# A change to a kernel

A Trainium2 kernel in raw Bass. Each change is traced through the code before it is run; then its result is given, and at the end why.

## The inputs

From the reference program:

~~~python
kernel_name = 'mk_xattn_seq_d4_seqx_r8_4fb54e'
~~~

The reference program's inputs, by name, type and shape:

~~~text
x: float32 [16, 128, 256]
ctx_2048: float32 [16, 128, 256]
mask_BxS2_ik0: int32 [16, 128]
mask_1x1xSxS2_fc1: float32 [1, 1, 128, 128]
mask_Bx1xSxS2_ff1: float32 [16, 1, 128, 128]
L0_xattn_Wq: float32 [16, 128]
L0_xattn_bq: float32 [16]
L0_xattn_Wk: float32 [16, 128]
L0_xattn_bk: float32 [16]
L0_xattn_Wv: float32 [128, 128]
L0_xattn_bv: float32 [128]
L1_xattn_q_w: float32 [256, 256]
L1_xattn_q_b: float32 [256]
L1_xattn_kv_w: float32 [256, 512]
L1_xattn_kv_b: float32 [512]
L1_xattn_out_w: float32 [256, 256]
L1_xattn_out_b: float32 [256]
L1_xattn_postnorm_w: float32 [256]
L1_xattn_mlp_w1: float32 [256, 1024]
L1_xattn_mlp_b1: float32 [1024]
L1_xattn_mlp_w2: float32 [1024, 256]
L1_xattn_mlp_b2: float32 [256]
L2_xattn_ln1_scale: float32 [256]
L2_xattn_ln1_offset: float32 [256]
L2_xattn_wq1: float32 [256, 2048]
L2_xattn_bq1: float32 [2048]
L2_xattn_wk1: float32 [256, 2048]
L2_xattn_bk1: float32 [2048]
L2_xattn_wv1: float32 [256, 2048]
L2_xattn_bv1: float32 [2048]
L2_xattn_wo1: float32 [2048, 256]
L2_xattn_bo1: float32 [256]
L2_xattn_bias_k1: float32 [1, 1, 16, 128]
L2_xattn_bias_v1: float32 [1, 1, 16, 128]
L2_xattn_ln2_scale: float32 [256]
L2_xattn_ln2_offset: float32 [256]
L2_xattn_wq2: float32 [256, 2048]
L2_xattn_bq2: float32 [2048]
L2_xattn_wk2: float32 [256, 2048]
L2_xattn_bk2: float32 [2048]
L2_xattn_wv2: float32 [256, 2048]
L2_xattn_bv2: float32 [2048]
L2_xattn_wo2: float32 [2048, 256]
L2_xattn_bo2: float32 [256]
L2_xattn_bias_k2: float32 [1, 1, 16, 128]
L2_xattn_bias_v2: float32 [1, 1, 16, 128]
L2_xattn_ln_mlp_scale: float32 [256]
L2_xattn_ln_mlp_offset: float32 [256]
L2_xattn_w_fc1: float32 [256, 1024]
L2_xattn_b_fc1: float32 [1024]
L2_xattn_w_fc2: float32 [1024, 256]
L2_xattn_b_fc2: float32 [256]
L3_xattn_ln1_s: float32 [256]
L3_xattn_ln1_b: float32 [256]
L3_xattn_w_qkv: float32 [256, 768]
L3_xattn_b_qkv: float32 [768]
L3_xattn_w_ao: float32 [256, 256]
L3_xattn_b_ao: float32 [256]
L3_xattn_ln2_s: float32 [256]
L3_xattn_ln2_b: float32 [256]
L3_xattn_w_q: float32 [256, 256]
L3_xattn_b_q: float32 [256]
L3_xattn_w_kv: float32 [256, 512]
L3_xattn_b_kv: float32 [512]
L3_xattn_w_co: float32 [256, 256]
L3_xattn_b_co: float32 [256]
L3_xattn_ln3_s: float32 [256]
L3_xattn_ln3_b: float32 [256]
L3_xattn_w1: float32 [256, 1024]
L3_xattn_b1: float32 [1024]
L3_xattn_w2: float32 [1024, 256]
L3_xattn_b2: float32 [256]
~~~

## The kernel

This version passes the check below. Parts that the changes do not touch are left out, as marked.

~~~python
from contextlib import ExitStack
import concourse.bass as bass
from concourse import mybir
F32 = mybir.dt.float32
F32R = mybir.dt.float32r
I32 = mybir.dt.int32
ALU = mybir.AluOpType
ACT = mybir.ActivationFunctionType
AX = mybir.AxisListType
P = 128
B, S, D = 16, 128, 256
DC = D // P
GB = 4
G = B // GB
T = GB * S
# ... lines 16 to 19 left out
H2, K2 = 16, 128
HG = 4
F = 1024
FC = F // P
# ... lines 24 to 34 left out
class Slot:
    def __init__(self, t, full=None, empty=None):
        self.t, self.full, self.empty = t, full, empty
        self.taken, self.uses, self.fills, self.freed = False, 0, 0, None
class Use:
    def __init__(self, slot):
        self.slot, self.t, self.n, self.before = slot, slot.t, slot.uses, slot.freed
class Ring:
    def __init__(self, slots):
        self.slots, self.n = list(slots), 0
    def full(self):
        return all(s.taken for s in self.slots)
    def spare(self):
        return not self.full()
    def take(self):
        assert not self.full(), "the ring is too short"
        while self.slots[self.n % len(self.slots)].taken:
            self.n += 1
        slot = self.slots[self.n % len(self.slots)]
        self.n += 1
        use = Use(slot)
        slot.taken, slot.uses = True, slot.uses + 1
        return use
def interleave(main, side, rate):
    due = 0.0
    for _ in main:
        due += rate
        while due >= 1.0:
            due -= 1.0
            next(side, None)
    for _ in side:
        pass
def run(stages):
    while True:
        try:
            next(stages)
        except StopIteration as end:
            return end.value
def chain(*parts):
    for part in parts:
        yield from part
class Plan:
    def __init__(self, nc, ctx):
        self.nc, self.ctx = nc, ctx
        self.order, self.place, self.counts, self.sems, self.use, self.info = [], {}, {}, {}, {}, {}
# ... lines 80 to 86 left out
    def sem(self, name):
        if name not in self.sems:
            self.sems[name] = self.ctx.enter_context(self.nc.semaphore(name.replace(".", "_").replace(":", "_")))
        return self.sems[name]
    def done(self, name, *key):
        stage = name.split(".")[1].split(":")[0]
        return self.sem(name), self.place[(stage, *key)]
# ... lines 94 to 105 left out
    def bank(self, ring, *key):
        u = self.use[key] = ring.take()
        if key[0] not in ("acc", "side"):
# ... lines 109 to 112 left out
    def free(self, *key, by=None):
        slot = self.use[key].slot
        slot.taken, slot.freed = False, by
    def until(self, ring):
        for _ in range(1000):
# ... lines 118 to 120 left out
        raise AssertionError("two chains of stages wait for each other's buffers")
# ... lines 122 to 130 left out
def matmul_split(e, out, st, mv, start, stop, check=True):
    passes = [(st[0], mv[0]), (st[0], mv[1]), (st[1], mv[0])]
# ... lines 133 to 135 left out
PHASES = ("l0", "l1", "l2a", "l3")
class Kernel:
    def __init__(self, nc, ctx, a, out):
        self.nc, self.ctx, self.a, self.out = nc, ctx, a, out
        self.pl = Plan(nc, ctx)
        self.norms, self.mlps, self.outs, self.nas, self.wts = {}, {}, {}, {}, {}
        self.x_done, self.dma_n = [None] * G, {}
        self.last_norm, self.slack = {}, 0
    def sb(self, name, shape, dt=F32, scope=None):
        return (scope or self.ctx).enter_context(self.nc.sbuf_tensor(name, shape, dt))
    def ring(self, name, n, shape, dt=F32, scope=None):
        return Ring([Slot(self.sb(f"{name}{i}", shape, dt, scope)) for i in range(n)])
    def banks(self, *ids):
        return Ring([self.bank_slots[i] for i in ids])
    def cols(self, name):
        at = 0
        for n, c in COLUMNS.items():
# ... lines 153 to 159 left out
    def load_weight(self, name, src, engine, view=None):
        pl, w = self.pl, self.wts[name]
# ... lines 162 to 164 left out
        for c0 in range(0, c, cs):
# ... lines 166 to 168 left out
            i = self.staging.slots.index(pl.use["staging", name, c0].slot)
# ... lines 170 to 175 left out
    def norm(self, u, g, src, src_done, gain, shift, rms, eps, dst, after=None, split=True):
        pl = self.pl
        yield from pl.until(self.xn)
        pl.slot(self.xn, "xn", u)
        self.norms[u] = dict(split=split, g=g, src=src, src_done=src_done, gain=gain, shift=shift, rms=rms, eps=eps, dst=dst, st=self.st,
                             xn_stage=self.xn_stage, last=self.last_norm.get(id(self.st)))
        self.last_norm[id(self.st)] = u
# ... lines 183 to 191 left out
        if self.xn_stage == "act.norm_xa" and not rms:
# ... lines 193 to 195 left out
        for half in range(2):
            pl.emit(self.xn_stage.split(".")[1], u, half)
# ... lines 198 to 202 left out
            pl.slot(self.ntmp, "ntmp", u)
        yield
        yield from self.pause()
        for c in range(DC):
            yield from pl.until(self.tr)
            pl.bank(self.tr, "norm_tr", u, c)
            pl.emit("norm_tr", u, c)
            pl.free("norm_tr", u, c)
            yield
            if split:
                pl.emit("norm_split", u, c)
        pl.free("xn", u, by=("full", "norm_tr", u, DC - 1))
        if not split:
            yield from self.pause()
            return ("empty", "norm_tr", u, DC - 1)
# ... lines 218 to 223 stand in the diff
    def bias_rows(self, key, g, bias, *events):
        self.pl.emit("x_bias", key, g=g, bias=bias, events=events)
        return ("pool.x_bias", key)
    def x_add(self, key, g, src, *events, kind="side"):
        for i in range(2):
            self.pl.emit("x_add", key, i, g=g, src=(kind, src), events=events)
            if kind == "side":
                self.pl.free("side", src, i)
        return ("empty", kind, src, 1)
    def project_cols(self, p, w, off, src, src_done, bias, dst, dst_key):
        pl = self.pl
        for j in range(DC):
            yield from pl.until(self.misc)
            pl.bank(self.misc, "cols", p, j)
            pl.emit("cols", p, j, w=w, off=off, src=src, src_done=src_done, bias=bias, dst=dst, dst_key=dst_key)
# ... lines 239 to 241 left out
    def project_rows(self, p, w, off, src, src_done, dst_key):
        pl = self.pl
        for h in range(2):
            yield from pl.until(self.misc)
            pl.bank(self.misc, "rows", p, h)
# ... lines 247 to 250 left out
    def barrier(self, name):
        self.pl.emit("phase", name)
    def norm_tiles(self, name, scope):
        return dict(st=self.sb(name + "_st", [P, GB, 6], F32, scope), mv=self.sb(name + "_mv", [P, GB, 2], F32, scope),
                    rs=self.sb(name + "_rs", [P, 5, GB], F32, scope))
    def plan(self):
        nc, a, pl = self.nc, self.a, self.pl
        self.x_tok = self.sb("x_tok", [P, B, D])
        self.ctxT = self.sb("ctxT", [P, 2, DC, B * S], F32R)
        self.ident = self.sb("ident", [P, P])
        self.head_mask = self.sb("head_mask", [P, HPT])
        self.parity, self.spare_row = self.sb("parity", [P, 2]), self.sb("spare_row", [P, 2])
        self.ones2 = self.sb("ones2", [P, 2, 2 * DH])
        self.eps = self.sb("eps", [P, 2])
        self.columns = self.sb("columns", [P, sum(COLUMNS.values())])
        self.ps_four = self.ctx.enter_context(nc.psum_tensor("ps_four", [P, 4, 512], F32))
        tiles = [self.ps_four[:, i, :] for i in range(4)]
        tiles += [self.ctx.enter_context(nc.psum_tensor(f"ps_{i}", [P, 512], F32))[:] for i in range(4, 8)]
        self.bank_slots = [Slot(t, pl.sem(f"pe.bank_full:{i}"), pl.sem(f"any.bank_empty:{i}")) for i, t in enumerate(tiles)]
        self.four_slot = Slot(self.ps_four, pl.sem("pe.four_full"), pl.sem("any.four_empty"))
        pl.emit("const")
        for phase in (self.plan_l0_l1, self.plan_l2_attention, self.plan_l3):
            with ExitStack() as scope:
                phase(scope)
        for g in range(G):
            pl.emit("store", g, after=self.x_done[g])
    def plan_l0_l1(self, scope):
# ... lines 278 to 290 stand in the diff
        with ExitStack() as l0_scope:
# ... lines 292 to 298 stand in the diff
        self.ctx_tok = self.ring("ctx_tok", 2, [P, GB, D], F32, scope)
        self.l0 = {k: self.ring("l0_" + k, n, s, F32, scope) for k, n, s in (
            ("qk", 2, [D0, 2, D]), ("v", 4, [P, 2, P]), ("prob", 2, [P, 2, D]), ("probT", 2, [P, 2, D]),
            ("mx", 2, [P, 4, 2]))}
        scores, tr, acc, misc = self.banks(0, 1), self.banks(2, 3), self.banks(4, 5), self.banks(6, 7)
        def load_group(g):
            pl.slot(self.ctx_tok, "ctx_tok", g)
            pl.emit("load_group", g)
        def weights():
            for n, name in (("wq", "q_w"), ("wkv", None)):
                if name is not None:
                    yield from self.load_weight("l1_" + n, a["L1_xattn_" + name], "pool")
                    continue
                pl.slot(self.staging, "staging", "l1_wkv")
                i = self.staging.slots.index(pl.use["staging", "l1_wkv"].slot)
# ... lines 314 to 320 left out
        def project(b):
            pl.bank(misc, "l0_qk", b)
            pl.bank(misc, "l0_v", b)
# ... lines 324 to 338 left out
        def values(b):
            pl.bank(tr, "l0_tr", b)
            pl.slot(self.l0["probT"], "probT", b)
            pl.emit("l0_values", b)
            pl.free("l0_tr", b)
            pl.free("prob", b, by=("full", "l0_tr", b))
        def out(b):
# ... lines 346 to 350 left out
            self.x_done[b // GB] = ("empty", "l0_out", b)
        load_group(0)
        load_group(1)
        w = weights()
        for step in range(B + 3):
            for off, f in ((0, project), (1, score), (3, out), (2, values)):
                if 0 <= step - off < B:
                    f(step - off)
            if step % GB == GB - 1 and step // GB + 2 < G:
                load_group(step // GB + 2)
            if step > 0:
                next(w, None)
        run(w)
        pl.emit("l1_loads")
    def plan_l1(self, scope):
# ... lines 366 to 382 stand in the diff
        bk1, pw, b1 = (self.cols(n) for n in ("L1_kv_b_k", "L1_xattn_postnorm_w", "L1_xattn_mlp_b1"))
        pl.bank(self.misc, "l1_mask_cols")
        pl.bank(self.misc, "l1_out_bias")
        pl.emit("l1_const")
        pl.free("l1_mask_cols")
        pl.free("l1_out_bias")
        begun, ready = {}, {}
        def begin(g):
            t = ("l1", g)
            yield from pl.until(xs)
            pl.slot(xs, "xs", t)
            for c in range(DC):
                yield from pl.until(self.tr)
                pl.bank(self.tr, "l1_xT", g, c)
                pl.emit("l1_xT", g, c, x_done=self.x_done[g])
# ... lines 398 to 406 left out
            for i, (src, done) in enumerate(((("ctx", g), None), (("xs", t), xs_done))):
# ... lines 408 to 410 left out
            q_done = yield from self.project_cols(("l1_q", g), "l1_wq", 0, ("xs", t), xs_done, self.cols("L1_xattn_q_b"),
# ... lines 412 to 414 left out
            begun[g] = dict(xs_done=xs_done, q_done=q_done, k_done=k_done)
            yield
        def values(g):
            t = ("l1", g)
            for i, (src, done) in enumerate(((("ctx", g), None), (("xs", t), begun[g]["xs_done"]))):
                yield from pl.until(vv[i])
                pl.slot(vv[i], "vv", t, i)
                for h in range(2):
                    yield from pl.until(self.misc)
                    pl.bank(self.misc, "rows", ("l1_v", g, i), h)
                    pl.emit("rows2", ("l1_v", g, i), h, w="l1_wv", off=0, src=src, src_done=done, dst_key=("vv", t, i))
                    pl.free("rows", ("l1_v", g, i), h)
                    yield
            pl.free("xs", t, by=("full", "rows", ("l1_v", g, 1), 1))
            ready[g] = ("empty", "rows", ("l1_v", g, 1), 1)
        def heads(n):
# ... lines 431 to 434 left out
            if n % GB == GB - 1:
                pl.free("qT", ("l1", g), by=("pool.l1_heads", n))
        def maxima(n, j):
# ... lines 438 to 443 left out
            if j == 1 and n % GB == GB - 1:
                pl.free("kT", ("l1", g), by=("full", "four", n, "max", 1))
                pl.free("keys", g, by=("full", "four", n, "max", 1))
        def shifted(n):
            yield from pl.until(self.tr)
            pl.bank(self.tr, "shift", n)
# ... lines 450 to 462 left out
        def over_v(n, j):
            g, b = n // GB, n % GB
            if j == 0:
                pl.bank(over, "over", n)
                pl.slot(rec, "rec", n)
                if b == 0:
                    pl.slot(ao, "ao", ("l1", g))
            pl.emit("l1_over", n, j, v_done=ready[g])
            if j == 1:
                pl.emit("l1_ao", n)
                pl.free("over", n)
                pl.free("rec", n, by=("pool.l1_ao", n))
                for s in range(2):
                    pl.free("pt", n, s, by=("full", "over", n))
                    if b == GB - 1:
                        pl.free("vv", ("l1", g), s, by=("full", "over", n))
        def end(g):
            t = ("l1", g)
            while ("l1_over", g * GB + GB - 1, 1) not in pl.place:
                yield
            yield from pl.until(self.work)
            pl.slot(self.work, "ys", g)
            pl.emit("l1_y0", g, x_done=self.x_done[g])
            for h in range(2):
                yield from pl.until(self.side)
                pl.bank(self.side, "out32", t, h)
                pl.emit("out32", t, h, w=self.plain["out_w"], over=("pool.l1_ao", g * GB + GB - 1))
                pl.free("out32", t, h)
                yield
            pl.free("ao", t, by=("full", "out32", t, 1))
            xb = self.bias_rows(t, g, self.l1_b2, ("pool.l1_y0", g), ("full", "l1_xT", g, DC - 1))
            yield from pl.until(hs)
            pl.slot(hs, "hs", t)
            h_done = yield from self.norm(t, g, ("ys", g), ("empty", "out32", t, 1), pw, None, True, 1e-6, ("hs", t),
                                          lambda: pl.free("ys", g, by=(self.xn_stage, t, 1)), split=False)
            yield from self.mlp32(t, ("hs", t), h_done, self.plain["mlp_w1"], self.plain["mlp_w2"], b1, ACT.Gelu_apprx_tanh,
                                       ("sp.l1_plain", 48))
            self.x_done[g] = self.x_add(t, g, t, xb)
        run(begin(0))
        rest = chain(values(0), begin(1), *(chain(values(g), begin(g + 1) if g + 1 < G else iter(()), end(g - 1))
                                            for g in range(1, G)))
        due = 0.0
        def fill(n):
            nonlocal due
            due += L1_RATE[min(n, B - 1) // GB]
            while due >= 1.0:
                due -= 1.0
                next(rest, None)
        heads(0)
        for n in range(B + 2):
            if n < B:
                maxima(n, 0)
            if n >= 2:
                while (n - 2) // GB not in ready:
                    next(rest)
                over_v(n - 2, 0)
            fill(n)
            if n < B:
                maxima(n, 1)
            if n >= 2:
                over_v(n - 2, 1)
            fill(n)
            if 1 <= n <= B:
                probs(n - 1, 0)
            if n < B:
                run(shifted(n))
            fill(n)
            if 1 <= n <= B:
                probs(n - 1, 1)
            if n + 1 < B:
                while (n + 1) // GB not in begun:
                    next(rest)
# ... lines 535 to 541 stand in the diff
        for k in range(FC + 1):
            if k < FC:
                yield from pl.until(self.misc)
                pl.bank(self.misc, "up32", m, k)
                yield from pl.until(self.hid32)
                pl.slot(self.hid32, "hid32", m, k)
                pl.emit("up32", m, k)
                pl.free("up32", m, k)
                yield
            if k == FC - 1:
                pl.free(*hs, by=("full", "up32", m, k))
            if k == 1:
                for i in range(2):
                    yield from pl.until(self.side)
                    pl.bank(self.side, "side", m, i)
            if k > 0:
                pl.emit("mlp_down", m, k - 1)
                pl.free("hid32", m, k - 1, by=("pe.mlp_down", m, k - 1))
                yield
    def plan_l2_attention(self, scope):
# ... lines 562 to 581 stand in the diff
        tr_ring, pv_ring = self.banks(2), self.banks(3)
        self.l2_bo = [sb(f"l2_bo{i}", [P, D]) for i in (1, 2)]
        pl.emit("l2_loads")
        wslots, h_done = {}, {}
        self.l2_h, self.l2_w, self.l2_w_done = {}, {}, {}
        def load_weights(at, hg):
            got = wslots[at, hg] = set()
            for k in ("wv", "wk", "wq", "wo"):
                pl.slot(W[k], "l2w", k, at, hg)
                yield from pl.until(staging)
                pl.slot(staging, "l2_staging", k, at, hg)
                i = staging.slots.index(pl.use["l2_staging", k, at, hg].slot)
                pl.emit("l2_w_load", k, at, hg, landed=self.dma(f"sp.l2_staging{i}"), slot=i)
                for half in range(2):
                    yield
                    pl.emit("l2_w", k, at, hg, half)
                pl.free("l2_staging", k, at, hg, by=("pool.l2_w", k, at, hg, 1))
                got.add(k)
        def normalise(at, g):
            n = str(at + 1)
            u = ("l2a", at, g)
            pl.slot(hT[g], "hT", at, g)
            def add_bias():
                self.x_done[g] = self.bias_rows(u, g, self.l2_bo[at], (self.xn_stage, u, 1))
            h_done[at, g] = yield from self.norm(u, g, None, self.x_done[g], self.cols(f"L2_xattn_ln{n}_scale"),
                                                 self.cols(f"L2_xattn_ln{n}_offset"), False, 1e-5, ("hT", at, g), add_bias)
        weights_ahead, norms_ahead = [], []
        def advance(chains, n):
            for _ in range(n):
                while chains and next(chains[0], run) is run:
                    chains.pop(0)
        items = [(at, hg, g, h) for at in range(2) for hg in range(H2 // HG) for g in range(G) for h in range(HG)]
        self.items = items
        N = len(items)
        self.l2_x = {}
        def project(n, what):
            if what == "v":
                tgt, b = n - n % HG + HG, n % HG
                if tgt >= N:
                    return
                at, hg, g, _ = items[tgt]
                if b == 0:
                    pl.slot(V, "V", tgt)
                while "wv" not in wslots[at, hg]:
# ... lines 626 to 629 left out
                if b == GB - 1 and g == G - 1:
                    pl.free("l2w", "wv", at, hg, by=("full", "l2_v", tgt, b))
                return
            at, hg, g, h = items[n]
            while len(wslots[at, hg]) < 4:
                advance(weights_ahead, 1)
            while (at, g) not in h_done:
                advance(norms_ahead, 1)
            pl.bank(proj, "l2_" + what, n)
            pl.slot(QT if what == "q" else KT, "l2_" + what + "T", n)
            pl.emit("l2_" + what, n, h_done=h_done[at, g])
            pl.free("l2_" + what, n)
            if what == "q" and hg == H2 // HG - 1 and h == HG - 1:
                pl.free("hT", at, g, by=("full", "l2_q", n))
            if h == HG - 1 and g == G - 1:
                pl.free("l2w", "w" + what, at, hg, by=("full", "l2_" + what, n))
# ... lines 646 to 655 left out
        def normalise_rows(n):
            at, hg, g, h = items[n]
            pl.emit("l2_norm", n, pb_free=("full", "l2_pbT", at - 1, g) if at else None)
            pl.free("l2_mx", n, by=("pool.l2_norm:n", n))
        def transposes(n):
            pl.bank(tr_ring, "l2_tr", n)
            pl.slot(PT, "l2_probT", n)
# ... lines 663 to 665 left out
        def values(n):
            at, hg, g, h = items[n]
            pl.bank(pv_ring, "l2_values", n)
            pl.slot(AO, "l2_ao", n)
            pl.emit("l2_values", n)
            pl.free("l2_values", n)
            pl.free("l2_probT", n, by=("full", "l2_values", n))
            if h == HG - 1:
                pl.free("V", n - h, by=("full", "l2_values", n))
        def output(n):
            at, hg, g, h = items[n]
            last = hg == H2 // HG - 1
            if h == 0:
                for i in range(2):
                    pl.bank(acc, "side", ("l2", n), i)
# ... lines 681 to 684 left out
            if last and h == HG - 1:
                pl.bank(proj, "l2_pbT", at, g)
                pl.slot(pbT, "pbT", at, g)
                pl.emit("l2_pbT", at, g)
                pl.free("l2_pbT", at, g)
            pl.emit("l2_out", n)
            pl.free("l2_ao", n, by=("pe.l2_out", n))
            if g == G - 1 and h == HG - 1:
                pl.free("l2w", "wo", at, hg, by=("pe.l2_out", n))
            done = ("pe.l2_out", n)
            if last and h == HG - 1:
                pl.emit("l2_out_bias", at, g)
                pl.free("pbT", at, g, by=("pe.l2_out_bias", at, g))
                done = ("pe.l2_out_bias", at, g)
            if h == HG - 1:
                self.x_done[g] = self.x_add(("l2", n - h), g, ("l2", n - h), done, self.x_done[g])
                if last and at == 0:
                    norms_ahead.append(normalise(1, g))
            nxt = (at, hg + 1) if not last else (at + 1, 0)
# ... lines 704 to 713 stand in the diff
            if step < N:
                project(step, "q")
            if 1 <= step <= N:
                normalise_rows(step - 1)
            if 2 <= step <= N + 1:
                values(step - 2)
            advance(weights_ahead, 1)
            advance(norms_ahead, 4 if step < 12 else 2)
            if step < N:
                project(step, "k")
            project(step - 2, "v")
            if 2 <= step <= N + 1:
                output(step - 2)
            if 1 <= step <= N:
                transposes(step - 1)
        self.barrier("l3")
    def plan_l3(self, scope):
        pl, a = self.pl, self.a
        self.phase, self.xn_stage = "l3", "act.norm_xa"
        sb = lambda n, s, dt=F32: self.sb(n, s, dt, scope)
# ... lines 734 to 736 left out
        self.l2m_b2 = sb("l2m_b2", [P, D])
        self.l3_rows = {n: sb("l3_" + n, [P, D]) for n in ("b_ao", "b_co", "b2")}
        self.mask1, self.l3_qb = sb("l3_mask1", [P, 2, S]), sb("l3_qb", [P, 2, 2, DC])
        W = self.l3_w = {n: sb("l3_" + n, [P, k, m]) for n, k, m in (
            ("w_qkv", DC, 3 * D), ("w_ao", DC, D), ("w_q", DC, D), ("w_co", DC, D), ("w1", DC, F), ("w2", FC, D))}
        self.wts["l3_w_kv"] = dict(t=sb("l3_w_kv", [P, 2, DC, 2 * D], F32R))
        self.work = self.xn = self.staging = self.ring("l3_work", 2, [P, GB * D], F32, scope)
# ... lines 744 to 746 left out
        self.st = self.norm_tiles("l3", scope)
        MS = self.ring("l3_mask2_", 2, [P, 2, GB, S], F32, scope)
        hsr = self.ring("l3_hs", 2, [P, DC * T], F32, scope)
# ... lines 750 to 753 left out
        ao = self.ring("l3_ao", 2, [P, DC, GB, S], F32, scope)
        self.hid32 = self.ring("l3_hid", 3, [P, T], F32, scope)
        self.l3_vv = [x.t for x in vv.slots]
        four, over = Ring([self.four_slot]), self.banks(4, 5, 6, 7)
        self.tr = self.misc = self.side = self.banks(*range(8))
# ... lines 759 to 762 left out
        def normalised(i, g, bias):
            u = ("l3n", i, g)
            yield from pl.until(hsr)
            pl.slot(hsr, "hs", u)
            def add_bias():
                self.x_done[g] = self.bias_rows(u, g, self.l3_rows[bias], (self.xn_stage, u, 1),
                                                ("empty", "l3_out_bias", 1))
            return (yield from self.norm(u, g, None, self.x_done[g], cols[f"ln{i}_s"], cols[f"ln{i}_b"], False, 1e-5,
                                         ("hs", u), add_bias, split=False))
        def plain_cols(kind, g, what, w, off, hs, hd, dst):
            for j in range(DC):
                yield from pl.until(self.misc)
                pl.bank(self.misc, "cols", (kind, g, what), j)
                pl.emit("l3_" + what, kind, g, j, w=w, off=off, hs=hs, hs_done=hd, dst=dst)
# ... lines 777 to 779 left out
        def begin(g):
# ... lines 781 to 784 left out
            kd = yield from plain_cols("a", g, "keys", W["w_qkv"], D, ("hs", u), hd, ("kT", t))
            yield from pl.until(qp)
            pl.slot(qp, "qp", t)
            qd = yield from plain_cols("a", g, "queries", W["w_qkv"], 0, ("hs", u), hd, ("qp", t))
            begun[t] = dict(k_done=kd, q_done=qd, hs_done=hd)
        def middle(g):
# ... lines 791 to 793 left out
            i = MS.slots.index(pl.use["mask2", g].slot)
# ... lines 795 to 803 left out
            qd = yield from plain_cols("b", g, "queries", W["w_q"], 0, ("hs", u), hd, ("qp", t))
            pl.free("hs", u, by=("full", "cols", ("b", g, "queries"), DC - 1))
            begun[t] = dict(k_done=kd, q_done=qd)
        def output(kind, g, w):
            n, t = self.units.index((kind, g, GB - 1)), ("l3" + kind, g)
            while ("l3_over", n, 1) not in pl.place:
                yield
            for h in range(2):
                yield from pl.until(self.side)
                pl.bank(self.side, "out32", t, h)
                pl.emit("out32", t, h, w=W[w], over=("pool.l3_ao", n))
                pl.free("out32", t, h)
                yield
            pl.free("ao", t, by=("full", "out32", t, 1))
            self.x_done[g] = self.x_add(t, g, t, self.x_done[g], kind="out32")
            yield
        def values(kind, g):
            u, t = ("l3n", 1, g), (kind, g)
            yield from pl.until(vv)
            pl.slot(vv, "vv", t)
            for h in range(2):
                yield from pl.until(self.misc)
                pl.bank(self.misc, "rows", ("l3v", *t), h)
                if kind == "a":
                    pl.emit("l3_values", g, h, hs=("hs", u), hs_done=begun[t]["hs_done"], dst=("vv", t))
                else:
                    pl.emit("rows2", ("l3v", *t), h, w="l3_w_kv", off=D, src=("ctx", g), src_done=None, dst_key=("vv", t))
                pl.free("rows", ("l3v", *t), h)
                yield
            if kind == "a":
                pl.free("hs", u, by=("full", "rows", ("l3v", *t), 1))
            ready[t] = ("empty", "rows", ("l3v", *t), 1)
        def norm2(g):
            t = ("l2m", g)
            yield from pl.until(hsr)
            pl.slot(hsr, "hs", t)
            def add_bias():
                self.x_done[g] = self.bias_rows(t, g, self.l2m_b2, (self.xn_stage, t, 1))
            h_done[t] = yield from self.norm(t, g, None, self.x_done[g], self.cols("L2_xattn_ln_mlp_scale"),
                                             self.cols("L2_xattn_ln_mlp_offset"), False, 1e-5, ("hs", t), add_bias, split=False)
# ... lines 844 to 907 left out
        self.tr = self.misc = self.side = over
# ... lines 909 to 938 left out
        self.tr = self.misc = self.side = self.banks(*range(8))
# ... lines 940 to 958 left out
    def sync_program(self, e):
        pl, a, q = self.pl, self.a, Queue(e)
# ... lines 961 to 1032 left out
        stages = dict(const=const, l0_loads=l0_loads, l1_loads=l1_loads, load_group=load_group, w_kv_load=w_kv_load,
# ... lines 1034 to 1040 left out
        q.wait_ge(sem("sp.store"), 16 * G)
        e.nop()
    def gpsimd_program(self, e):
        pl, q = self.pl, Queue(e)
# ... lines 1045 to 1084 left out
        def w_pool(name, c0):
            f = pl.info["w_pool", name, c0]
            t = self.wts[name]["t"]
            st = use["staging", name, c0].t[:, 0:f["m"] * f["n"]].rearrange("p (c n) -> p c n", c=f["m"])
            hi, lo = (t[:, s, c0:c0 + f["m"], :] for s in (0, 1))
            q.wait_ge(*pl.event(f["landed"]))
            e.tensor_scalar(hi, st, 1.0, 1.0, ALU.mult, ALU.mult).then_inc(sem("pool.w_pool:hi"), 1)
            q.wait_ge(*pl.done("pool.w_pool:hi", name, c0))
            e.tensor_tensor(lo, st, f32(hi), ALU.subtract).then_inc(sem("pool.w_pool"), 1)
        def w_kv(i):
            st = use["staging", "l1_wkv"].t[:].rearrange("p (c n s) -> p c n s", c=DC, s=2)[:, :, :, i]
            hi, lo = self.wkv[:, i, 0], self.wkv[:, i, 1]
            q.wait_ge(*pl.event(pl.info["w_kv_load",]["landed"]))
            e.tensor_scalar(hi, st, 1.0, 1.0, ALU.mult, ALU.mult).then_inc(sem("pool.w_kv:hi"), 1)
            q.wait_ge(*pl.done("pool.w_kv:hi", i))
            e.tensor_tensor(lo, st, f32(hi), ALU.subtract).then_inc(sem("pool.w_kv"), 1)
        def l2_w(k, at, hg, half):
# ... lines 1102 to 1104 left out
            st = u[:].rearrange("p (c n) -> p c n", c=c)[:, cs]
# ... lines 1106 to 1108 left out
            e.tensor_scalar(hi, st, 1.0, 1.0, ALU.mult, ALU.mult).then_inc(sem("pool.l2_w:hi"), 1)
            q.wait_ge(*pl.done("pool.l2_w:hi", k, at, hg, half))
            e.tensor_tensor(lo, st, f32(hi), ALU.subtract).then_inc(sem("pool.l2_w"), 1)
# ... lines 1112 to 1139 left out
        def l1_ao(n):
            ao, rec = use["ao", ("l1", n // GB)].t[:, :, n % GB, :], use["rec", n].t
            q.wait_ge(*pl.event(("empty", "over", n)))
            q.wait_ge(*pl.done("act.l1_ao", n))
            e.tensor_tensor(ao, ao, rec[:].rearrange("p (j t) -> p j t", j=2), ALU.mult).then_inc(sem("pool.l1_ao"), 1)
        def l3_ao(n):
            kind, g, b = self.units[n]
            ao, rec = use["ao", ("l3" + kind, g)].t[:, :, b, :], use["den", n].t
            q.wait_ge(*pl.event(("empty", "over", "l3", n)))
            q.wait_ge(*pl.done("act.l3_ao", n))
            e.tensor_tensor(ao, ao, rec[:].rearrange("p (j t) -> p j t", j=2), ALU.mult).then_inc(sem("pool.l3_ao"), 1)
        def l1_y0(g):
            ys, u = use["ys", g].t[:].rearrange("p (b d) -> p b d", b=GB), use["ys", g]
            q.wait_ge(*pl.event(pl.info["l1_y0", g]["x_done"]))
# ... lines 1154 to 1176 left out
        stages = dict(const=const, l0_scores=l0_scores, w_pool=w_pool, w_kv=w_kv, l2_w=l2_w, x_bias=x_bias, l3_const=l3_const, l3_scores=l3_scores, l1_ao=l1_ao, l3_ao=l3_ao, l1_const=l1_const,
# ... lines 1178 to 1182 left out
    def scalar_program(self, e):
        pl, q = self.pl, Queue(e)
# ... lines 1185 to 1209 left out
        def l1_xT(g, c):
            bk, xs = use["l1_xT", g, c], use["xs", ("l1", g)]
            q.wait_ge(*pl.event(("full", "l1_xT", g, c)))
            q.wait_ge(*pl.event(xs.before))
            e.activation(xs.t[:, 0, c, :], bk.t, ACT.Copy).then_inc(sem("act.l1_xT"), 1)
# ... lines 1215 to 1231 left out
        def norm_xa(u, half):
            nm = self.norms[u]
            rs, xn = nm["st"]["rs"], use["xn", u]
            if half == 0:
# ... lines 1236 to 1238 left out
                q.wait_ge(*pl.event(xn.before))
# ... lines 1240 to 1243 left out
        def norm_tr(u, c):
            nm, bk = self.norms[u], use["norm_tr", u, c]
            tmp = use["ntmp", u] if nm["split"] else use[nm["dst"]]
            q.wait_ge(*pl.event(("full", "norm_tr", u, c)))
# ... lines 1248 to 1269 left out
        def up32(m, k):
            f, bk, hid = self.mlps[m], use["up32", m, k], use["hid32", m, k]
            q.wait_ge(*pl.event(("full", "up32", m, k)))
            q.wait_ge(*pl.event(hid.before))
            table(f["func"])
            e.activation(hid.t[:], bk.t, f["func"], bias=f["b1"][:, k:k + 1]).then_inc(bk.slot.empty, 1)
# ... lines 1276 to 1309 left out
        def ao(stage, bk, rec, ao, b, place):
# ... lines 1311 to 1313 left out
            q.wait_ge(*pl.event(ao.before))
            e.activation(ao.t[:, :, b, :], bk.t[:, 0:2 * S].rearrange("p (j t) -> p j t", j=2), ACT.Copy).then_inc(bk.slot.empty, 1)
            q.wait_ge(sem(f"act.{stage}:l"), place)
            e.activation(rec.t[:], rec.t[:], ACT.Exp, scale=-1.0).then_inc(sem(f"act.{stage}"), 1)
        def l1_ao(n):
# ... lines 1319 to 1338 left out
        def l2_scores(n):
            pr, mx = use["l2_prob", n], use["l2_mx", n].t
            banks = [use["l2_scores", n, i] for i in range(2)]
# ... lines 1342 to 1345 left out
            for b in range(GB):
                ins = e.activation(pr.t[:, b, 0:S + 1], banks[b // 2].t[:, (b % 2) * (S + 2):(b % 2) * (S + 2) + S + 1],
                                   ACT.Exp, bias=mx[:, 1, b:b + 1], scale=float(K2) ** -0.5, accum_out=mx[:, 2, b:b + 1])
                if b % 2:
                    ins.then_inc(banks[b // 2].slot.empty, 1)
        def l2_values(n):
            at, hg, g, h = self.items[n]
            bk, ao, hd = use["l2_values", n], use["l2_ao", n], hg * HG + h
            q.wait_ge(*pl.event(("full", "l2_values", n)))
            q.wait_ge(*pl.event(ao.before))
            e.activation(ao.t[:, 0, :], bk.t, ACT.Identity, bias=self.cols(f"L2_xattn_bv{at + 1}")[:, hd:hd + 1]).then_inc(
                sem("act.l2_values"), 1)
        def l2_pbT(at, g):
            bk, pt = use["l2_pbT", at, g], use["pbT", at, g]
            q.wait_ge(*pl.event(("full", "l2_pbT", at, g)))
            q.wait_ge(*pl.event(pt.before))
            e.activation(pt.t[:].rearrange("h b t -> h (b t)"), bk.t[0:H2, :], ACT.Copy).then_inc(bk.slot.empty, 1)
        stages = dict(const=const, l0_project=l0_project, l0_scores=l0_scores, l1_xT=l1_xT, norm_rstd=norm_rstd, norm_xa=norm_xa,
                      norm_tr=norm_tr, cols=cols, l1_probs=l1_probs, up32=up32, l3_keys=l3_keys, l3_queries=l3_queries, l3_probs=l3_probs, l3_shift=l3_shift, l1_ao=l1_ao, l3_ao=l3_ao,
# ... lines 1365 to 1370 left out
    def vector_program(self, e):
        pl, q = self.pl, Queue(e)
# ... lines 1373 to 1380 left out
        def l1_const():
# ... lines 1382 to 1390 left out
            e.tensor_tensor(self.l1_ob[:], self.l1_ob[:], bk.t[:, 0:D], ALU.add).then_inc(bk.slot.empty, 1)
# ... lines 1392 to 1452 left out
        def w_dve(name, c0):
            f = pl.info["w_dve", name, c0]
            t = self.wts[name]["t"]
            st = use["staging", name, c0].t[:, 0:f["m"] * f["n"]].rearrange("p (c n) -> p c n", c=f["m"])
            hi, lo = (t[:, s, c0:c0 + f["m"], :] for s in (0, 1))
            q.wait_ge(*pl.event(f["landed"]))
            e.tensor_copy(hi, st).then_inc(sem("dve.w_dve:hi"), 1)
            q.wait_ge(*pl.done("dve.w_dve:hi", name, c0))
            e.tensor_tensor(lo, st, f32(hi), ALU.subtract).then_inc(sem("dve.w_dve"), 1)
        def l1_xT(g, c):
            bk, xs = use["l1_xT", g, c], use["xs", ("l1", g)].t
            q.wait_ge(*pl.done("act.l1_xT", g, c))
            e.tensor_tensor(xs[:, 1, c, :], bk.t, f32(xs[:, 0, c, :]), ALU.subtract).then_inc(bk.slot.empty, 1)
        def l1_key_mask(g):
            mi, ky = use["mask_i", g].t, use["keys", g]
            q.wait_ge(sem("sp.l1_mask"), 16 * pl.place["l1_mask_load", g])
# ... lines 1469 to 1478 left out
        def norm_stats(u, half):
            nm = self.norms[u]
            st = nm["st"]["st"]
# ... lines 1482 to 1487 left out
        def norm_var(u):
            nm = self.norms[u]
            st, mv, rs = (nm["st"][k] for k in ("st", "mv", "rs"))
            q.wait_ge(*pl.done("dve.norm_stats", u, 1))
            if nm["last"] is not None:
                q.wait_ge(*pl.done("act.norm_rstd", nm["last"]))
# ... lines 1494 to 1510 left out
        def norm_xn(u, half):
            nm = self.norms[u]
            mv, rs = nm["st"]["mv"], nm["st"]["rs"]
            xn = use["xn", u]
            if half == 0:
                q.wait_ge(*pl.done("act.norm_rstd", u))
                q.wait_ge(*pl.event(xn.before))
# ... lines 1518 to 1524 left out
        def norm_split(u, c):
# ... lines 1526 to 1528 left out
            q.wait_ge(*pl.event(("empty", "norm_tr", u, c)))
# ... lines 1530 to 1534 left out
        def x_add(key, i):
# ... lines 1536 to 1543 left out
            elif src in self.mlps:
                q.wait_ge(*pl.done("pe.mlp_down", src, FC - 1))
# ... lines 1546 to 1598 left out
        def l2_scores(n):
# ... lines 1600 to 1608 left out
            e.tensor_scalar(mx.t[:, 1, :], mx.t[:, 0, :], -(float(K2) ** -0.5), None, ALU.mult).then_inc(
# ... lines 1610 to 1620 left out
        def l2_values(n):
            at, hg, g, h = self.items[n]
            bk, ao, hd = use["l2_values", n], use["l2_ao", n].t, hg * HG + h
            q.wait_ge(*pl.done("act.l2_values", n))
            e.scalar_tensor_tensor(out=ao[:, 1, :], in0=bk.t, scalar=self.cols(f"L2_xattn_bv{at + 1}")[:, hd:hd + 1],
                                   in1=f32(ao[:, 0, :]), op0=ALU.add, op1=ALU.subtract).then_inc(bk.slot.empty, 1)
        def l2_bw(at, hg):
            bk, n = use["l2_bw", at, hg], str(at + 1)
            if hg == 0:
# ... lines 1630 to 1632 left out
                if at:
                    q.wait_ge(*pl.event(("full", "l2_bw", at - 1, H2 // HG - 1)))
                    q.wait_ge(*pl.done("pe.l2_out_bias", at - 1, G - 1))
# ... lines 1636 to 1641 left out
            if hg == 0:
                e.tensor_copy(self.BW[:], bk.t[0:H2, 0:D]).then_inc(bk.slot.empty, 1)
            else:
                q.wait_ge(*pl.event(("empty", "l2_bw", at, hg - 1)))
                e.tensor_tensor(self.BW[:], self.BW[:], bk.t[0:H2, 0:D], ALU.add).then_inc(bk.slot.empty, 1)
        self.rms = 0
        stages = dict(const=const, l1_const=l1_const, rows2=rows2, l1_max=l1_max, l1_shift=l1_shift,
# ... lines 1649 to 1657 left out
    def tensor_program(self, e):
        pl, q = self.pl, Queue(e)
# ... lines 1660 to 1710 left out
        def l1_xT(g, c):
            q.wait_ge(*pl.event(pl.info["l1_xT", g, c]["x_done"]))
# ... lines 1713 to 1785 left out
        def out32(t, h):
            f, ao = pl.info["out32", t, h], use["ao", t].t
            wo = f["w"]
# ... lines 1789 to 1795 left out
        def up32(m, k):
            f = self.mlps[m]
            w1 = f["w1"]
            hs = use[f["hs"]].t[:].rearrange("p (c t) -> p c t", c=DC)
# ... lines 1800 to 1805 left out
        def norm_tr(u, c):
            xn = use["xn", u].t[:].rearrange("p (b d) -> p b d", b=GB)
            q.wait_ge(*pl.done(self.norms[u]["xn_stage"], u, 1))
# ... lines 1809 to 1812 left out
        def mlp_down(m, k):
            f, hid = self.mlps[m], use["hid32", m, k].t
            q.wait_ge(*pl.event(("empty", "up32", m, k)))
            banks = [fill("side", m, i) for i in range(2)]
# ... lines 1817 to 1849 left out
        def plain_cols(f, key):
            hs = use[f["hs"]].t[:].rearrange("p (c t) -> p c t", c=DC)
# ... lines 1852 to 1861 left out
        def l3_values(g, h):
            f = pl.info["l3_values", g, h]
            hs, w = use[f["hs"]].t[:].rearrange("p (c t) -> p c t", c=DC), self.l3_w["w_qkv"]
# ... lines 1865 to 1913 left out
        def l2_v(tgt, b):
            at, hg, g, _ = self.items[tgt]
# ... lines 1916 to 1922 left out
        def l2_q(n):
            at, hg, g, h = self.items[n]
            w, hT = weights_ready("wq", at, hg), use["hT", at, g].t
# ... lines 1926 to 1977 left out
        def l2_pbT(at, g):
# ... lines 1979 to 1984 left out
        def l2_out(n):
            at, hg, g, h = self.items[n]
            last, ao, w = hg == H2 // HG - 1, use["l2_ao", n].t, weights_ready("wo", at, hg)
            q.wait_ge(*pl.event(("empty", "l2_values", n)))
            banks = [fill("side", ("l2", n - h), i) for i in range(2)]
# ... lines 1990 to 1994 left out
        def l2_out_bias(at, g):
            n = self.items.index((at, H2 // HG - 1, g, 0))
            pt = use["pbT", at, g].t
            q.wait_ge(*pl.event(("empty", "l2_pbT", at, g)))
            q.wait_ge(*pl.event(("empty", "l2_bw", at, H2 // HG - 1)))
# ... lines 2000 to 2004 left out
        stages = dict(const=const, four_taken=four_taken, four_given=four_given, l1_const=l1_const, l1_max=l1_max,
# ... lines 2006 to 2047 left out
~~~

## The check

Each version is built for the chip and then run in the instruction-level simulator with its race detector on. The run must end, and the outputs must be finite and agree with the reference within bounds. A version can fail by a data race, a semaphore race, a deadlock, NaN or inf, wrong values, a read of memory that it has not written, or a refusal by the build. The simulator fills memory that was never written with NaN and refuses most reads of bytes that still belong to an earlier tile.

## Change 1, to the kernel above

~~~diff
--- before.py
+++ after.py
@@ -218,6 +218,19 @@
         pl.free("ntmp", u, by=("dve.norm_split", u, DC - 1))
         yield
         return ("dve.norm_split", u, DC - 1)
+    def within(self, stages, tr, work, st, xn_stage):
+        while True:
+            here = self.tr, self.misc, self.side, self.work, self.xn, self.st, self.xn_stage
+            self.tr = self.misc = self.side = tr
+            self.work = self.xn = work
+            self.st, self.xn_stage = st, xn_stage
+            try:
+                next(stages)
+            except StopIteration:
+                return
+            finally:
+                self.tr, self.misc, self.side, self.work, self.xn, self.st, self.xn_stage = here
+            yield
     def pause(self):
         for _ in range(self.slack):
             yield
@@ -278,13 +291,16 @@
         pl, a = self.pl, self.a
         self.phase = "l01"
         sb = lambda n, s, dt=F32: self.sb(n, s, dt, scope)
+        self.plain = {n: sb("l1_" + n, [P, k, m]) for n, k, m in (("out_w", DC, D), ("mlp_w1", DC, F), ("mlp_w2", FC, D))}
+        self.l1_ob, self.l1_b2 = sb("l1_ob", [P, D]), sb("l1_b2", [P, D])
+        self.l1_end = dict(work=self.ring("l1_work", 2, [P, GB * D], F32, scope), hs=self.ring("l1_hs", 1, [P, DC * T], F32, scope),
+                           ao=self.ring("l1_ao", 2, [P, DC, GB, S], F32, scope), hid=self.ring("l1_hid", 3, [P, T], F32, scope),
+                           st=self.norm_tiles("l1", scope))
         self.wqT, self.wkT, self.wvT = (sb(n, [P, m]) for n, m in (("wqT", D0), ("wkT", D0), ("wvT", P)))
         self.bq0, self.bk0, self.bv0 = sb("bq0", [D0, 1]), sb("bk0", [D0, 1]), sb("bv0", [P, 1])
         self.wts["l1_wq"] = dict(t=sb("l1_wq", [P, 2, DC, D], F32R))
-        self.plain = {n: sb("l1_" + n, [P, k, m]) for n, k, m in (("out_w", DC, D), ("mlp_w1", DC, F), ("mlp_w2", FC, D))}
         self.wkv = sb("l1_wkv", [P, 2, 2, DC, D], F32R)
         self.wts["l1_wk"], self.wts["l1_wv"] = dict(t=self.wkv[:, 0]), dict(t=self.wkv[:, 1])
-        self.l1_ob, self.l1_b2 = sb("l1_ob", [P, D]), sb("l1_b2", [P, D])
         self.mask_rows, self.mask_f, self.mask_cols = sb("mask_rows", [B, S], I32), sb("mask_f", [B, S]), sb("mask_cols", [P, B])
         self.ones = sb("ones_rows", [P, P], F32R)
         pl.emit("l0_loads")
@@ -292,7 +308,6 @@
             self.plan_l0(l0_scope)
         self.barrier("l1")
         self.plan_l1(scope)
-        self.barrier("l2a")
     def plan_l0(self, scope):
         pl, a = self.pl, self.a
         self.staging, self.staging_name = self.ring("staging", 2, [P, 1024], F32, scope), "staging"
@@ -366,17 +381,15 @@
         pl = self.pl
         self.phase, self.xn_stage = "l1", "act.norm_xa"
         sb = lambda n, s, dt=F32: self.sb(n, s, dt, scope)
-        self.work = self.xn = self.ring("l1_work", 2, [P, GB * D], F32, scope)
-        self.st = self.norm_tiles("l1", scope)
-        xs, hs = self.ring("l1_xs", 1, [P, 2, DC, T], F32R, scope), self.ring("l1_hs", 1, [P, DC * T], F32, scope)
+        self.work = self.xn = self.l1_end["work"]
+        self.st, hs, ao, self.hid32 = (self.l1_end[k] for k in ("st", "hs", "ao", "hid"))
+        xs = self.ring("l1_xs", 1, [P, 2, DC, T], F32R, scope)
         qT, kT = self.ring("l1_qT", 2, [P, DC, GB, S], F32, scope), self.ring("l1_kT", 2, [P, DC, GB, 2, S], F32, scope)
         qp, kp = self.ring("l1_qp", 2, [P, DC, 2, S], F32, scope), self.ring("l1_kp", 2, [P, DC, 2, 2 * S], F32, scope)
         mt, qa = self.ring("l1_mt", 2, [P, 4 * S], F32, scope), self.ring("l1_qa", 2, [P, 4, S], F32, scope)
         pt, rec = self.ring("l1_pt", 2, [P, 4, 4 * S], F32, scope), self.ring("l1_rec", 2, [P, 2 * S], F32, scope)
-        ao = self.ring("l1_ao", 2, [P, DC, GB, S], F32, scope)
         vv = [self.ring(f"l1_vv{i}", 1, [P, GB, 2, D], F32, scope) for i in range(2)]
         mask_i, keys = self.ring("l1_mask_i", 1, [P, GB, S], I32, scope), self.ring("l1_keys", 1, [P, GB, S], F32R, scope)
-        self.hid32 = self.ring("l1_hid", 3, [P, T], F32, scope)
         self.mt, self.vv = [x.t for x in mt.slots], [x.slots[0].t for x in vv]
         four, over = Ring([self.four_slot]), self.banks(4)
         self.tr = self.misc = self.side = self.banks(5, 6, 7)
@@ -535,7 +548,11 @@
                 heads(n + 1)
             fill(n)
         run(rest)
-        run(end(G - 1))
+        last = end(G - 1)
+        for _ in range(2):
+            next(last)
+        self.barrier("l2a")
+        self.l1_last = self.within(last, self.banks(0, 1, 4, 5), self.work, self.st, self.xn_stage)
     def mlp32(self, m, hs, hs_done, w1, w2, b1, func, landed):
         pl = self.pl
         self.mlps[m] = dict(hs=hs, hs_done=hs_done, w1=w1, w2=w2, b1=b1, func=func, landed=landed)
@@ -562,20 +579,20 @@
         pl, a = self.pl, self.a
         self.phase, self.xn_stage = "l2a", "dve.norm_xn"
         sb = lambda n, s, dt=F32: self.sb(n, s, dt, scope)
-        hT = [Ring([Slot(sb(f"l2_hT{g}", [P, 2, DC, T], F32R))]) for g in range(G)]
-        W = {k: self.ring("l2_" + k, 2, [P, 2, DC, HG * K2], F32R, scope) for k in ("wq", "wk", "wv")}
-        W["wo"] = self.ring("l2_wo", 2, [P, 2, HG, D], F32R, scope)
+        shapes = {**{k: [P, 2, DC, HG * K2] for k in ("wq", "wk", "wv")}, "wo": [P, 2, HG, D]}
+        second = {k: Slot(sb(f"l2_{k}1", s, F32R)) for k, s in shapes.items()}
+        PT, AO = self.ring("l2_probT", 1, [P, T], F32, scope), self.ring("l2_ao", 1, [P, 2, T], F32R, scope)
+        pbT = self.ring("l2_pbT", 1, [H2, GB, S], F32, scope)
+        hT = [Ring([Slot(sb(f"l2_hT{g}", [P, 2, DC, T], F32R))]) for g in (3, 2, 1, 0)][::-1]
+        W = {k: Ring([Slot(sb(f"l2_{k}0", s, F32R)), second[k]]) for k, s in shapes.items()}
         staging = self.ring("l2_staging", 3, [P, DC * HG * K2], F32, scope)
         self.xn = self.ntmp = self.staging = staging
         V = self.ring("l2_V", 2, [P, GB, HG * K2], F32, scope)
         QT = self.ring("l2_qT", 2, [P, T], F32, scope)
         KT = self.ring("l2_kT", 2, [P, GB, S + 2], F32, scope)
         PR = self.ring("l2_prob", 2, [P, GB, S + 2], F32, scope)
-        PT = self.ring("l2_probT", 1, [P, T], F32, scope)
-        AO = self.ring("l2_ao", 1, [P, 2, T], F32R, scope)
         MX = self.ring("l2_mx", 2, [P, 4, GB], F32, scope)
         self.pb = sb("l2_pb", [P, B, H2])
-        pbT = self.ring("l2_pbT", 1, [H2, GB, S], F32, scope)
         self.BW, self.dv, self.dsel = sb("l2_bw", [H2, D]), sb("l2_dv", [P, H2]), sb("l2_dsel", [P, H2, H2])
         self.st = self.norm_tiles("l2a", scope)
         self.tr, acc, proj, score_ring = self.banks(2, 3), self.banks(4, 5), self.banks(6, 7), self.banks(0, 1)
@@ -704,10 +721,16 @@
             if g == 1 and h == 0 and nxt[0] < 2 and nxt not in wslots:
                 wslots[nxt] = set()
                 weights_ahead.append(load_weights(*nxt))
-        interleave(load_weights(0, 0), normalise(0, 0), 1.5)
-        norms_ahead += [normalise(0, g) for g in range(1, G)]
+        def until_norm(stages):
+            while ("norm_tr", ("l1", G - 1), DC - 1) not in pl.place:
+                yield next(stages, None)
+        interleave(until_norm(self.l1_last), chain(load_weights(0, 0), normalise(0, 0)), 2.5)
         for n in range(-HG, -2):
             project(n, "v")
+        interleave(self.l1_last, chain(normalise(0, 1), normalise(0, 2)), 1.4)
+        for slot in (*second.values(), *PT.slots, *AO.slots, *pbT.slots):
+            slot.freed = self.x_done[G - 1]
+        norms_ahead.append(normalise(0, G - 1))
         for step in range(N + 3):
             if 1 <= step <= N:
                 scores(step - 1)
~~~

### Trace

1. Hunks in order.
- `within` is new: it swaps `tr, misc, side, work, xn, st, xn_stage` around each `next`.
- `plan_l0_l1` allocates `plain`, `l1_ob`, `l1_b2` and `l1_end` (work, hs, ao, hid, st) first. Its trailing `barrier("l2a")` goes.
- `plan_l1` takes these tiles from `l1_end`.
- At its end, `end(G - 1)` is advanced twice, the barrier is emitted, and the rest is wrapped for banks 0, 1, 4, 5.
- `plan_l2_attention` allocates the second weight slots, PT, AO, pbT and hT3 first.
- The L2 opening interleaves `l1_last` with weights and norms, then sets `slot.freed`.

2. The L1 tiles allocated first, most of them still live after the barrier, in bytes per partition from the scope base.
- `out_w` 2048, `mlp_w1` 8192, `mlp_w2` 8192: 18432.
- `l1_ob` and `l1_b2`, 1024 each: 20480.
- work 2 x 4096: 28672. hs 4096: 32768.
- ao 2 x 4096: 40960. hid 3 x 2048: 47104.
- st 96 + 32 + 80 = 208: 47312.

3. L2 tiles from the same base.
- Second wq, wk, wv, each 2\*2\*512\*4 = 8192: 24576. wo 2\*4\*256\*4 = 8192: 32768.
- PT 2048: 34816. AO 4096: 38912. pbT 2048: 40960.
- hT3 8192: 49152.

So hT3 ends above 47312 and hT2 begins at 49152. Small padding of the three st tiles does not fill the 1840 bytes between. The reversed comprehension leaves `hT[0]` as g = 0 and `hT[3]` at the lowest address. Every other L2 tile, including W slot 0, staging, V, `l2_bo` and the L2 st, lies above the live L1 tiles.

4. Do L0 tiles still fit, now that 26832 bytes (work, hs, ao, hid, st) are live during L0? Persistent tiles come to about 51 KiB, of which `x_tok` is 16384 and `ctxT` 32768. The L1 common tiles come to about 35 KiB and `l1_end` to 26. Staging, ctx_tok, qk, v, prob and probT add about 32. Some tiles are not printed, but the sum of about 145 KiB is far from 208. The L1 and L2 phases hold the same set of tiles as before, in another order.

5. What runs before the barrier? `run(rest)` has exhausted `end(2)` and all values. For `end(3)`, `("l1_over", 15, 1)` is already placed, so the while does not yield. Two work slots are free, so `until` returns. `l1_y0` is emitted, then out32 h = 0 and the first yield, then out32 h = 1 and the second yield. Both out32 stages, which read `ao` and `out_w`, precede `barrier("l2a")`. The same holds for qT, kT, vv, keys and xs. The barrier's engine code is left out; its emission point still follows every use of L1 tiles other than `l1_end`, `mlp_w1`, `mlp_w2` and `l1_b2`.

6. What does the remainder touch? `bias_rows` reads `l1_b2`. The norm uses work (ys and xn), st, hs and a `columns` entry. mlp32 reads `mlp_w1`, `mlp_w2`, hs and hid. x_add writes `x_tok` rows of group 3. With `split=False` no ntmp is taken, and ntmp is the one ring `within` does not swap. `self.hid32` is not reassigned in the printed L2 code. All of these tiles are in `l1_end` or `plain`, are `l1_b2`, or are persistent.

7. Does the swap leak? Each `next(stages)` runs under `try`, and `finally` restores `here` before the yield. The free lambda reads `self.xn_stage` inside the swap, giving "act.norm_xa". The `add_bias` of `normalise` runs outside it, giving "dve.norm_xn". `last_norm` is keyed by `id(self.st)`, and `l1_end` keeps that dict alive, so the id is not recycled.

8. PSUM. L2 norms use banks 2 and 3, and `project(n, "v")` for n = -4, -3 (tgt = 0, b = 0 and 1) uses 6 and 7. The L1 tail uses 0, 1, 4, 5. Rings wrap the same Slot objects, so `taken`, uses and the full and empty counts stay common. The mlp holds two side banks and leaves two for up32. Score and acc banks are first taken in the step loop, after the second `interleave` has exhausted `l1_last`. Banks 0 to 3 were under `four_slot` in L1, and the barrier stands between. No bank has two holders.

9. Can the generators stall? `until_norm` stops once `("norm_tr", ("l1", 3), 1)` is in place, a key that `pl.emit("norm_tr", u, c)` writes. It calls plain `next`, so it does not close `l1_last`. hs was freed by the `end(2)` mlp at k = 7. hid has three slots, each freed in the next trip. The side chain runs weights, then `normalise(0, 0)`, one after the other, with three staging slots. No circular hold appears.

10. Are writes over the live bytes ordered after their reads? The second weights cover bytes 0 to 32768: mlp weights, b2, work, hs. `load_weights(0, 0)` takes ring index 0, the `l2_{k}0` slot, above the region. `(0, 1)` is queued at g == 1, h == 0 in the step loop, after `slot.freed = self.x_done[G - 1]`. `Use` copies `slot.freed` to `before`. The wait on it in `l2_w` falls in unprinted lines, but the same ring already needs it when weights (1, 0) reuse slot 0 that PE has read.

11. PT, AO and pbT cover 32768 to 40960, exactly the L1 ao ring, whose last reader is out32 before the barrier. They are safe even without `freed`; ACT also waits `ao.before` and `pt.before`. DVE's AO half waits `pl.done("act.l2_values", n)`.

12. hT3 covers hid and st, and its slot gets no `freed`. Is it ordered? `normalise(0, 3)` first executes after `l1_last` has ended, so it passes the new `x_done[3]` as `src_done`. Its hT write follows stats, xn, transpose and split of that x. x_add waits `pl.done("pe.mlp_down", src, FC - 1)`, so the hid, `mlp_w2`, hs and `mlp_w1` reads are finished. st reads end with xn, which precedes the mlp. `xb` is among the x_add events, covering the `l1_b2` read. The data chain closes this one.

13. `x_tok`: the norms interleaved with the tail are groups 0, 1 and 2, whose `x_done` was set by earlier ends. The tail writes group 3. `norms_ahead` holds only (0, 3), and `while (at, g) not in h_done: advance(...)` pulls it before its first projection. The rows are disjoint.

14. `x_done[3]` is `("empty", "side", ("l1", 3), 1)`. Its key stays in `pl.use`, and later increments on that bank only raise the count, so a `wait_ge` keeps its meaning.

15. Weighing: no fault follows from the printed lines. The riskiest new access is the Pool write of the second weight slots over `mlp_w1`, `mlp_w2` and the work tiles, closed by `slot.freed = self.x_done[G - 1]` with x_add's wait on the last `mlp_down`. Next is hT3 over hid, closed by `src_done`. What remains is the unseen barrier and `l2_w` waits. The forecast is a pass.

Verdict before the run: it passes the check (chance of passing: 84 in 100).

### Result

The version passed the check. It also gave the right result on a Trainium2 chip.

## Why change 1 passed

A near version failed with a data race:

~~~text
RaceCondition: Single-core race (core 0)
WRITE(l2_wk0) without proper synchronization with prior op READ(l1_st) which is DVE instruction #244, but this WRITE is only synchronized with DVE instructions through #239.
Prior Instruction I-6146 : DVE BNStatsAggregate wait:S[act_norm_rstd]>=3 out=[dt.float32@l1_mv_set:[[8, 128], [1, 2]]] in=[dt.float32@l1_st_set:[[24, 128], [1, 6]]] 
Current Instruction I-432 :  PL TensorTensor wait:S[pool_l2_w_hi]>=4 out=[dt.float32r@l2_wk0_set+1536:[[2048, 128], [1, 512]]] in=[dt.float32@l2_staging1_set+512:[[1024, 128], [1, 512]], dt.float32@l2_wk0_set+512:[[2048, 128], [1, 512]]] op=AluOpType.subtract  update:S[pool_l2_w]++1
~~~

From that version to this one:

~~~diff
--- before.py
+++ after.py
@@ -582,6 +582,8 @@
         shapes = {**{k: [P, 2, DC, HG * K2] for k in ("wq", "wk", "wv")}, "wo": [P, 2, HG, D]}
         second = {k: Slot(sb(f"l2_{k}1", s, F32R)) for k, s in shapes.items()}
+        PT, AO = self.ring("l2_probT", 1, [P, T], F32, scope), self.ring("l2_ao", 1, [P, 2, T], F32R, scope)
+        pbT = self.ring("l2_pbT", 1, [H2, GB, S], F32, scope)
+        hT = [Ring([Slot(sb(f"l2_hT{g}", [P, 2, DC, T], F32R))]) for g in (3, 2, 1, 0)][::-1]
         W = {k: Ring([Slot(sb(f"l2_{k}0", s, F32R)), second[k]]) for k, s in shapes.items()}
-        hT = [Ring([Slot(sb(f"l2_hT{g}", [P, 2, DC, T], F32R))]) for g in range(G)]
         staging = self.ring("l2_staging", 3, [P, DC * HG * K2], F32, scope)
         self.xn = self.ntmp = self.staging = staging
@@ -590,9 +592,6 @@
         KT = self.ring("l2_kT", 2, [P, GB, S + 2], F32, scope)
         PR = self.ring("l2_prob", 2, [P, GB, S + 2], F32, scope)
-        PT = self.ring("l2_probT", 1, [P, T], F32, scope)
-        AO = self.ring("l2_ao", 1, [P, 2, T], F32R, scope)
         MX = self.ring("l2_mx", 2, [P, 4, GB], F32, scope)
         self.pb = sb("l2_pb", [P, B, H2])
-        pbT = self.ring("l2_pbT", 1, [H2, GB, S], F32, scope)
         self.BW, self.dv, self.dsel = sb("l2_bw", [H2, D]), sb("l2_dv", [P, H2]), sb("l2_dsel", [P, H2, H2])
         self.st = self.norm_tiles("l2a", scope)
@@ -730,5 +729,5 @@
             project(n, "v")
         interleave(self.l1_last, chain(normalise(0, 1), normalise(0, 2)), 1.4)
-        for slot in second.values():
+        for slot in (*second.values(), *PT.slots, *AO.slots, *pbT.slots):
             slot.freed = self.x_done[G - 1]
         norms_ahead.append(normalise(0, G - 1))
~~~

It could most easily have broken where L2 tiles lie over the L1 tiles that the tail of `end(G - 1)` still uses after `self.barrier("l2a")`. Those end with `l1_st` and its companions at bytes 47104 to 47312 from the scope base.

The line that keeps it right is `for g in (3, 2, 1, 0)][::-1]`, placed with PT, AO and pbT before slot 0 of W. The second weight slots take 0 to 32768, PT, AO and pbT take 32768 to 40960, and hT3 takes 40960 to 49152. `l2_wk0` then starts at 81920. hT3 is first written by `normalise(0, G - 1)`, appended after the tail is planned, so its source event is the tail's own `x_done[3]`.

In the near version W slot 0 followed the second slots directly, so `l2_wk0` lay at 40960 to 49152. The message's output, `l2_wk0_set+1536`, is 6144 bytes in, exactly 47104. `load_weights(0, 0)` runs beside the tail norm and its slot has no `freed`. The Pool write was therefore ordered only through DVE #239, while BNStatsAggregate, #244, reads `l1_st_set`.

The rule, from the code and the message: a tile over bytes still live after the barrier needs an event behind the last reader.

The trace in hindsight. The forecast was right. Steps 2, 3 and 12 decided it: live bytes to 47312, hT3 to 49152, and hT3 written only behind the tail's `x_done[3]`. The message agrees with this count: its write begins at 47104 and overlaps `l1_st`.

Step 6 is false in "the one ring `within` does not swap": the saved tuple has seven names, and `self.staging`, which L2 also reassigns, is missing too. This is harmless, since the tail loads no weights.

Steps 5, 10 and 11 rested on the unprinted barrier program and `l2_w` waits. The pass settles those doubts for this program, including the space estimate of step 4. "Safe even without `freed`" in step 11 was not run for this layout.

To carry over. When work is carried past a phase barrier, add up the bytes its tiles occupy and, for each next-phase tile over them, find the event that puts its first write after their last read. Tiles written early must lie outside that range.
